# A change to a kernel

A Trainium2 kernel in raw Bass. Each change is traced through the code before it is run; then its result is given, and at the end why.

## The reference

~~~python
import numpy as np
import jax
import jax.numpy as jnp
def _softmax(x, axis=-1):
    return jax.nn.softmax(x, axis=axis)
def _gelu(x):
    return jax.nn.gelu(x, approximate=True)
def _silu(x):
    return jax.nn.silu(x)
def _sigmoid(x):
    return jax.nn.sigmoid(x)
def _layernorm(x, axis=-1, eps=1e-05):
    m = jnp.mean(x, axis=axis, keepdims=True)
    v = jnp.var(x, axis=axis, keepdims=True)
    return (x - m) / jnp.sqrt(v + eps)
def _scatter_add(tgt, idx, src, axis=0):
    return tgt.at[idx].add(src)
def _segment_sum(src, seg, n):
    return jax.ops.segment_sum(src, seg, n)
kernel_name = 'mk_cond_resid_d2_seqx_r2_80887e'
def setup_inputs(seed: int=0):
    np.random.seed(seed)
    _w = jnp.asarray
    def _rec_inputs():
        import jax
        import jax.numpy as jnp
        _rk = jax.random.key(seed)
        x = 0.5 + 0.2887 * jax.random.normal(jax.random.fold_in(_rk, 1), (2, 2048, 512), jnp.float32)
        _lenS = 2048 - jax.random.randint(jax.random.fold_in(_rk, 7), (2,), 0, max(1, 2048 // 4) + 1, jnp.int32)
        _lenS2 = 2048 - jax.random.randint(jax.random.fold_in(_rk, 8), (2,), 0, max(1, 2048 // 4) + 1, jnp.int32)
        condB_zX = jax.random.uniform(jax.random.fold_in(_rk, 11), (2,), jnp.float32, 0.0, 0.983423)
        condB_zY = jax.random.uniform(jax.random.fold_in(_rk, 12), (2,), jnp.float32, 0.0, 0.979075)
        condB_zR = jax.random.uniform(jax.random.fold_in(_rk, 13), (2,), jnp.float32, 0.0, 0.9968)
        itok_B_0_2 = jax.random.randint(jax.random.fold_in(_rk, 14), (2,), 0, 3, jnp.int32)
        return (x, condB_zX, condB_zY, condB_zR, itok_B_0_2)
    x, condB_zX, condB_zY, condB_zR, itok_B_0_2 = _rec_inputs()
    def _L0_cond_setup():
        import jax, jax.numpy as jnp
        import numpy as np
        key = jax.random.key(seed)
        k1, k2, k3, k4 = jax.random.split(key, 4)
        B, H, W = (64, 512, 512)
        return {'y': jax.random.uniform(k1, (B, H, W), dtype=jnp.float32), 'zX': jax.random.uniform(k2, (B, 1), dtype=jnp.float32), 'zY': jax.random.uniform(k3, (B, 1), dtype=jnp.float32), 'zR': jax.random.uniform(k4, (B, 1), dtype=jnp.float32), 'dx': 1, 'dy': 1}
    _L0_cond_all = _L0_cond_setup()
    _L0_cond_in = {k: v for k, v in _L0_cond_all.items() if k in ()}
    del _L0_cond_all
    def _L1_cond_setup():
        import jax, jax.numpy as jnp
        import numpy as np
        NEG_INF = -1e+30
        key = jax.random.key(seed)
        k1, k2, k3, k4, k5 = jax.random.split(key, 5)
        B, S, D, A = (16, 512, 512, 128)
        hidden = jax.random.normal(k1, (B, S, D), dtype=jnp.float32)
        W1 = jax.random.normal(k2, (D, A), dtype=jnp.float32) / np.sqrt(D)
        b1 = jax.random.normal(k3, (A,), dtype=jnp.float32) * 0.01
        v = jax.random.normal(k4, (A,), dtype=jnp.float32) / np.sqrt(A)
        prompt_type_ids = jax.random.randint(k5, (B,), 0, 3, dtype=jnp.int32)
        return {'hidden': hidden, 'W1': W1, 'b1': b1, 'v': v, 'prompt_type_ids': prompt_type_ids}
    _L1_cond_all = _L1_cond_setup()
    _L1_cond_in = {k: v for k, v in _L1_cond_all.items() if k in ('W1', 'b1', 'v')}
    del _L1_cond_all
    return {'x': x, 'condB_zX': condB_zX, 'condB_zY': condB_zY, 'condB_zR': condB_zR, 'itok_B_0_2': itok_B_0_2, 'L1_cond_W1': _L1_cond_in['W1'], 'L1_cond_b1': _L1_cond_in['b1'], 'L1_cond_v': _L1_cond_in['v']}
def reference(x, condB_zX, condB_zY, condB_zR, itok_B_0_2, L1_cond_W1, L1_cond_b1, L1_cond_v):
    import jax
    import jax.numpy as jnp
    def _L0_cond_ref(y, zX, zY, zR, dx, dy):
        import jax, jax.numpy as jnp
        import numpy as np
        yp_x = jnp.pad(y, ((0, 0), (0, 0), (1, 1)), mode='reflect')
        lap_x = (yp_x[:, :, :-2] - 2.0 * y + yp_x[:, :, 2:]) / (dx * dx)
        yp_y = jnp.pad(y, ((0, 0), (1, 1), (0, 0)), mode='reflect')
        lap_y = (yp_y[:, :-2, :] - 2.0 * y + yp_y[:, 2:, :]) / (dy * dy)
        du_dt = zX[:, :, None] * lap_x + zY[:, :, None] * lap_y + zR[:, :, None] * y * (1.0 - y)
        return du_dt
    def _L1_cond_ref(hidden, W1, b1, v, prompt_type_ids):
        import jax, jax.numpy as jnp
        import numpy as np
        NEG_INF = -1e+30
        B, S, D = hidden.shape
        attn_in = jnp.tanh(jnp.einsum('bsd,da->bsa', hidden, W1) + b1)
        scores = jnp.einsum('bsa,a->bs', attn_in, v)
        idx = jnp.arange(S)
        j = idx[:, None]
        l = idx[None, :]
        prefix_m = l <= j
        postfix_m = l >= j
        cloze_m = l != j
        pt = prompt_type_ids[:, None, None]
        mask = jnp.where(pt == 0, prefix_m[None], jnp.where(pt == 1, postfix_m[None], cloze_m[None]))
        masked_scores = jnp.where(mask, scores[:, None, :], NEG_INF)
        p = jax.nn.softmax(masked_scores, axis=-1)
        cnt = jnp.sum(mask, axis=-1).astype(hidden.dtype)
        pooled = jnp.einsum('bjl,bld->bjd', p, hidden) / cnt[..., None]
        return pooled
    x = x + _L0_cond_ref(x, condB_zX[:, None], condB_zY[:, None], condB_zR[:, None], 1, 1)
    x = x + _L1_cond_ref(x, L1_cond_W1, L1_cond_b1, L1_cond_v, itok_B_0_2)
    return x
_drawn_inputs = setup_inputs
def setup_inputs(seed=0):
    import zlib
    import numpy as np
    out = dict(_drawn_inputs(seed))
    spreads = {}
    factors = {}
    for name, (base, spread) in spreads.items():
        noise = np.random.default_rng([zlib.crc32(name.encode()), seed]).standard_normal(out[name].shape)
        drawn = base * np.exp(spread * noise) if base else spread * noise
        out[name] = jnp.asarray(drawn.astype(out[name].dtype))
    for name, factor in factors.items():
        out[name] = (out[name] * factor).astype(out[name].dtype)
    return out
~~~

## The kernel

This version passes the check below. Parts that the changes do not touch are left out, as marked.

~~~python
from contextlib import ExitStack
import concourse.bass as bass
from concourse import mybir
NB = 2
S = 2048
D = 512
A = 128
P = 128
DC = D // P
R = P - 2
KG = 8
GB = 4
FULL = 2 * KG
REST = S - FULL * R
HALF = P // 2
PAIRS = NB * KG + 1
LAST = NB * FULL
TILES = LAST + 1
BIG = 1.0e30
V_MAX = 20.0
CLAMP = 80.0
# ... lines 22 to 27 stand in the diff
    ALU, ACT = mybir.AluOpType, mybir.ActivationFunctionType
    ctx = ExitStack()
    with ctx:
        def sb(name, shape, dt=f32):
            return ctx.enter_context(nc.sbuf_tensor(name, shape, dt))
        def pb(name, shape):
            return ctx.enter_context(nc.psum_tensor(name, shape, f32))
        def sem(name):
            return ctx.enter_context(nc.semaphore(name))
        X1 = sb("X1", [P, TILES, D])
        xin = sb("xin", [P, XS, 2, D])
        XT = sb("XT", [P, S])[:, :]
        lr = sb("lr", [P, 3, 2, D])
        sq = sb("sq", [P, 3, 2, D])
        x1T = sb("x1T", [P, 2, DC, GB * P])
        outs = sb("outs", [P, OS, D])
        hT = sb("hT", [A, GB * P])
        hTz = sb("hTz", [A, P])
        M4 = sb("M4", [P, 2, GB, P])
        Mz = sb("Mz", [P, P])
        ident = sb("ident", [P, P])
# ... lines 49 to 53 left out
        scl = sb("scl", [P, 2])
        nscl = sb("nscl", [P, 2])
        bia = sb("bia", [P, 2])
        W1s = sb("W1s", [P, DC, A])
        vb = sb("vb", [A, 2])
        zrow = sb("zrow", [1, 3, NB])
        vabs = sb("vabs", [A, 1])
        z = sb("z", [P, 3, 3])
        cdia = sb("cdia", [P, 3])
        nzR = sb("nzR", [P, 3])
        one = sb("one", [P, 1])
        spare = sb("spare", [P, 1])
# ... lines 66 to 71 stand in the diff
        tfrow = sb("tfrow", [1, NB])
        tf = sb("tf", [P, NB])
        t = sb("t", [P, 3, NB])
        allow = sb("allow", [P, 3, NB])
        pen = sb("pen", [P, 3, NB])
        cslope = sb("cslope", [P, NB])
        cbase = sb("cbase", [P, NB])
        f = sb("f", [P, 2])
        fasti = sb("fasti", [P, 1], i32)
        srow = xin[:, 0:2, :, :].rearrange("p a b d -> p (a b d)")
        w0 = xin[:, 2:4, :, :].rearrange("p a b d -> p (a b d)")
# ... lines 83 to 85 left out
        den = sq[:, 0:2, :, :].rearrange("p a b d -> p (a b d)")
        tb = lr[:, 2, :, :].rearrange("p a (k d) -> p (a k) d", d=P)
        tbm = sq[:, 2, 0, 0:P]
# ... lines 89 to 95 left out
        tps = pb("tps", [P, 2, D])
        U = pb("U", [P, 2, D])
        hps = pb("hps", [P, D])
        sps = pb("sps", [P, D])
# ... lines 100 to 106 stand in the diff
        s_ti = sem("s_ti")
        s_w = sem("s_w")
        s_rows = sem("s_rows")
        s_zall = sem("s_zall")
        s_col = sem("s_col")
        s_vb = sem("s_vb")
        s_tf = sem("s_tf")
# ... lines 114 to 120 stand in the diff
        s_con = sem("s_con")
        s_pat = sem("s_pat")
        s_scl = sem("s_scl")
        s_nscl = sem("s_nscl")
        s_msk = sem("s_msk")
        s_pool = sem("s_pool")
        s_tri = sem("s_tri")
        s_vabs = sem("s_vabs")
        s_v1 = sem("s_v1")
        s_bia = sem("s_bia")
        s_fast = sem("s_fast")
        s_sq = sem("s_sq")
        s_lr = sem("s_lr")
        s_A = sem("s_A")
# ... lines 135 to 138 left out
        s_sqd = sem("s_sqd")
        s_A0 = sem("s_A0")
        s_sq0 = sem("s_sq0")
        s_lr0 = sem("s_lr0")
        s_sqd0 = sem("s_sqd0")
        s_ev0 = sem("s_ev0")
        s_vert = sem("s_vert")
        s_ev = sem("s_ev")
        s_T = sem("s_T")
        s_xT = sem("s_xT")
        s_h = sem("s_h")
        s_hT = sem("s_hT")
        s_hz = sem("s_hz")
# ... lines 152 to 157 stand in the diff
        s_lc = sem("s_lc")
        s_Lz = sem("s_Lz")
        s_f = sem("s_f")
# ... lines 161 to 166 left out
        s_dg = [sem(f"s_dg{n}") for n in range(NB)]
        s_arg = [sem(f"s_arg{n}") for n in range(NB)]
        s_exp = [sem(f"s_exp{n}") for n in range(NB)]
        s_nat = [sem(f"s_nat{n}") for n in range(NB)]
        s_gst = [sem(f"s_gst{n}") for n in range(NB)]
        block = ctx.enter_context(nc.Block())
        def tiles_of(p):
# ... lines 174 to 179 stand in the diff
            return LAST if j == LAST else GB * (j // GB) + ORDER[j % GB]
        def place(i):
            k, b = divmod(i, GB)
            return b // 2, R * (2 * k + b % 2)
        def bank(j):
            if j < LAST - 2:
                return U[:, j % 2, :]
            return tps[:, 0, :] if j == LAST else xps[:, j % 2, :]
        def carried(j):
            i = in_order(j)
            n, r = place(i)
            if r == R * (FULL - 1):
                return HALF * n, LAST
# ... lines 193 to 197 left out
        def home(p):
            return U if p in (1, 3) else xps
        def gone(p):
            return {1: 0, 2: 1, 3: 2, 4: 3}.get(p, p)
        def loads_of(p, h):
            if p == PAIRS - 1:
                return 4 if h == 0 else 0
            return 3 if p < NB and h == 0 else 1
        def loaded(p, h):
            return 16 * sum(loads_of(q, h) for q in range(p % XS, p + 1, XS))
        def near_loaded(p):
            return 16 * sum(5 if q < NB else 4 for q in ASIDE if q <= p and (aside(q) - aside(p)) % 2 == 0)
        def stored(q):
            return 16 * (len(range(q, TILES, OS)) + (1 if LAST % OS == q else 0))
        @block.sync
        def _(sp):
            def load(p):
                to = xin[:, p % XS, :, :]
                if p >= XS:
                    q = p - XS
                    sp.wait_ge(s_lr, q + 1)
                    if q in ASIDE:
                        sp.wait_ge(s_ux, aside(q))
                    else:
                        sp.wait_ge(s_sq, inside(q))
                        sp.wait_ge(s_A, inside(q))
                if p == PAIRS - 1:
                    for n in range(NB):
                        at = HALF * n
# ... lines 227 to 243 stand in the diff
                    sp.wait_ge(s_ud, m - 2)
                for h, i in enumerate(tiles_of(p)):
                    n, r = place(i)
                    for q in range(2):
                        at = r - 2 + 2 * q
                        sp.dma_start(near[:, m % 2, q, h, :], x[n, at:at + P, :]).then_inc(s_near[m % 2], 16)
            def store(j):
                i = in_order(j)
                src = outs[:, j % OS, :]
                sp.wait_ge(s_o, j + 1)
                if i == LAST:
                    sp.dma_start(out[0, S - REST:S, :], src[1:REST + 1, :]).then_inc(s_store[j % OS], 16)
                else:
                    n, r = place(i)
                    sp.dma_start(out[n, r:r + R, :], src[1:R + 1, :]).then_inc(s_store[j % OS], 16)
# ... lines 259 to 262 left out
            sp.dma_start(W1s[:, :, :], W1.rearrange("(c p) a -> p c a", p=P)).then_inc(s_w, 16)
            load_near(3)
            for p in range(4, 2 * XS - 1):
# ... lines 266 to 268 left out
            for k in range(KG):
                j = GB * (k - 1)
                for h in range(2):
                    p = 2 * k + 2 * XS - 1 + h
# ... lines 273 to 279 left out
            for j in range(GB * (KG - 1), LAST):
                store(j)
            store(LAST)
            for q in range(OS):
                sp.wait_ge(s_store[q], stored(q))
        def x_there(eng, p, h):
            eng.wait_ge(s_x[p % XS][h], loaded(p, h))
        @block.scalar
        def _(act):
            for q, zz in enumerate((zX, zY, zR)):
                act.dma_start(zrow[:, q, :], zz.rearrange("(o n) -> o n", o=1)).then_inc(s_small, 16)
            act.dma_start(rows[:, 0, :], v.rearrange("(o a) -> o a", o=1)).then_inc(s_rows, 16)
            act.dma_start(rows[:, 1, :], b1.rearrange("(o a) -> o a", o=1)).then_inc(s_rows, 16)
            act.dma_start(ti[:, :], itok.rearrange("(o n) -> o n", o=1)).then_inc(s_ti, 16)
# ... lines 294 to 303 stand in the diff
                    x_there(act, p, h)
                if p >= 3:
                    act.wait_ge(s_ev, p - 2)
                nc.scalar.activation(sq[:, p % 3, 0:w, :], xin[:, p % XS, 0:w, :], ACT.Square).then_inc(s_sq, 1)
            def factor_of_x(p):
                n = kind(p)
                for h in range(2):
                    x_there(act, p, h)
                act.wait_ge(s_ev, gone(p))
                act.wait_ge(s_tri, 2)
                nc.scalar.activation(home(p)[:, :, :], xin[:, p % XS, :, :], ACT.Identity,
                                     bias=cdia[:, n:n + 1], scale=nzR[:, n:n + 1]).then_inc(s_u, 1)
# ... lines 316 to 322 stand in the diff
                                     tps[:, i % 2, :].rearrange("p (c t) -> p c t", c=DC), ACT.Copy).then_inc(s_xT, 1)
            def tanh(k):
                act.wait_ge(s_h, k + 2)
                if k >= 1:
                    act.wait_ge(s_s, k)
                if k == 0:
                    act.wait_ge(s_vb, 1)
                nc.scalar.activation(hT[:, :], hps[:, :], ACT.Tanh, bias=vb[:, 1:2]).then_inc(s_hT, 1)
            def tanh_last():
                act.wait_ge(s_hz, 1)
                nc.scalar.activation(hTz[:, :], xps[:, 0, 0:P], ACT.Tanh, bias=vb[:, 1:2]).then_inc(s_hzT, 1)
            def exp(k):
                i = GB * k
# ... lines 336 to 345 stand in the diff
                act.wait_ge(s_e, k + 1)
                if k >= 2:
                    act.wait_ge(s_U, GB * (k - 1))
                if k == 0:
                    act.wait_ge(s_msk, 2)
                for m in range(GB):
                    i = in_order(GB * k + m)
                    nc.scalar.activation(M4[:, k % 2, i - GB * k, :], maskT[:, 0, :], ACT.Copy, scale=e[:, i:i + 1]).then_inc(s_M, 1)
            def weights_last():
                act.wait_ge(s_e, KG + 1)
                nc.scalar.activation(Mz[:, :], maskT[:, 1, :], ACT.Copy, scale=e[:, LAST:TILES]).then_inc(s_M, 1)
            def carry(j):
                at, to = carried(j)
                act.wait_ge(s_U, j + 1)
                act.wait_ge(s_T, to + 1)
                nc.scalar.activation(X1[at:at + 1, to, :], bank(j)[0:1, :], ACT.Copy).then_inc(s_cz, 1)
            def columns():
                act.wait_ge(s_col, 1)
                nc.scalar.activation(vb[:, :], col, ACT.Copy).then_inc(s_vb, 1)
                nc.scalar.activation(vabs[:, :], col[:, 0:1], ACT.Abs).then_inc(s_vabs, 1)
# ... lines 366 to 373 stand in the diff
            def halves_taken():
                act.wait_ge(s_zlast, 2)
                to = cdia[:, 2:3]
                nc.scalar.activation(nzR[:, 2:3], z[:, 2, 2:3], ACT.Copy, scale=-1.0).then_inc(s_cz2, 1)
                nc.scalar.activation(to, z[:, 0, 2:3], ACT.Identity, bias=one[:, 0:1], scale=-2.0).then_inc(s_cz2, 1)
                act.wait_ge(s_cz2, 2)
                nc.scalar.activation(spare[:, :], z[:, 1, 2:3], ACT.Identity, bias=to, scale=-2.0).then_inc(s_cz2, 1)
                act.wait_ge(s_cz2, 3)
                nc.scalar.activation(to, z[:, 2, 2:3], ACT.Identity, bias=spare[:, 0:1], scale=1.0).then_inc(s_cz2, 1)
            def biases():
                act.wait_ge(s_v1, 1)
# ... lines 385 to 404 stand in the diff
                if k == KG - 1:
                    keep_x1T(LAST)
                tanh(k)
                if k + 1 < KG:
                    for i in group(k + 1)[0:2]:
# ... lines 410 to 415 left out
                if 2 * k + 4 in ASIDE:
                    factor_of_x(2 * k + 4)
                if 2 * k + 6 < PAIRS and 2 * k + 6 not in ASIDE:
# ... lines 419 to 424 stand in the diff
                    exp_last()
                if k >= 1 and 2 * k + 4 in ASIDE:
                    carry(j + 2)
                    carry(j + 3)
                if 2 * k + 5 in ASIDE:
                    factor_of_x(2 * k + 5)
                if k >= 1 and 2 * k + 4 not in ASIDE:
                    carry(j + 2)
# ... lines 433 to 438 stand in the diff
            act.dma_start(out[1, S - REST:S, :], outs[HALF + 1:HALF + REST + 1, LAST % OS, :]).then_inc(s_store[LAST % OS], 16)
            act.wait_ge(s_fast, 1)
            short = act.value_load(fasti[0:1, 0:1])
            with act.If(short == 0):
                for n in range(NB):
                    act.wait_ge(s_arg[n], 1)
                    nc.scalar.activation(ab[:, :, :], ab[:, :, :], ACT.Exp).then_inc(s_exp[n], 1)
                    for q, w in enumerate((w0, w1, w2)):
                        act.wait_ge(s_arg[n], 2)
                        nc.scalar.activation(w, w, ACT.Exp).then_inc(s_exp[n], 1)
# ... lines 449 to 462 left out
        def _(pool):
            seq = [0]
            def link(ins):
                seq[0] += 1
                ins.then_inc(s_pool, 1)
# ... lines 468 to 474 stand in the diff
            def left_right(p):
                w = len(tiles_of(p))
                src, to = xin[:, p % XS, 0:w, :], lr[:, p % 3, 0:w, :]
                for h in range(w):
                    x_there(pool, p, h)
                if p >= 3:
                    pool.wait_ge(s_ev, p - 2)
                pool.tensor_tensor(to[:, :, 0:D:D - 1], src[:, :, 1:D - 1:D - 3], src[:, :, 1:D - 1:D - 3], ALU.add)
                pool.tensor_tensor(to[:, :, 1:D - 1], src[:, :, 0:D - 2], src[:, :, 2:D], ALU.add).then_inc(s_lr, 1)
            def above_below(p):
                m = aside(p)
                pool.wait_ge(s_near[m % 2], near_loaded(p))
                pool.wait_ge(s_ev, p - 2)
                pool.tensor_tensor(sq[:, p % 3, :, :], near[:, m % 2, 0, :, :], near[:, m % 2, 1, :, :], ALU.add).then_inc(s_ud, 1)
# ... lines 489 to 492 left out
            pool.memset(one[:, :], 1.0).then_inc(s_one, 1)
            pool.memset(unit, 1.0).then_inc(s_one, 1)
            link(pool.memset(scl[:, 0:1], 1.0))
            link(pool.affine_select(out=scl[:, 0:1], in_=scl[:, 0:1], compare_op=ALU.is_ge, fill=0.0, base=R,
                                    pattern=[[0, 1]], channel_multiplier=-1))
            link(pool.memset(scl[0:1, 0:1], 0.0))
# ... lines 499 to 502 left out
            link(pool.affine_select(out=ident[:, :], in_=ident[:, :], compare_op=ALU.not_equal, fill=1.0, base=0,
# ... lines 504 to 519 left out
            pool.nop().then_inc(s_msk, 1)
            def sums(k):
                for h in range(2):
# ... lines 523 to 525 left out
                    pool.tensor_tensor(cs[:, :, q + 1], cs[:, :, q], e[:, GB * k + h:GB * k + h + 3:2], ALU.add).then_inc(s_cs, 1)
# ... lines 527 to 536 left out
        def _(dve):
# ... lines 538 to 540 left out
                def link(ins):
                    seq[0] += 1
                    ins.then_inc(s, 1)
                    dve.wait_ge(s, seq[0])
# ... lines 545 to 547 left out
            def settings():
                vec.memset(ident[:, :], 0.0).then_inc(s_set, 1)
                vec.memset(offd[:, :], 0.0).then_inc(s_set, 1)
                vec.memset(maskT[:, :, :], 1.0).then_inc(s_set, 1)
                link(vec.memset(scl[:, 1:2], 0.0))
                for n in range(NB):
                    link(vec.memset(scl[HALF * n:HALF * n + REST, 1:2], 1.0))
                    link(vec.memset(scl[HALF * n:HALF * n + 1, 1:2], 0.0))
                    link(vec.memset(scl[HALF * n + REST:HALF * n + REST + 1, 1:2], 1.0))
# ... lines 557 to 559 left out
                vec.nop().then_inc(s_scl, 1)
                for q, (a, b) in enumerate(((1, P), (1, HALF), (HALF + 1, P))):
                    link(vec.tensor_copy(onesC[:, q, a:b], scl[:, 0:1].to_broadcast([P, b - a])))
                link(vec.tensor_copy(cnt[:, :], cnti[:, :]))
                link(vec.tensor_copy(cnt[HALF:P, FULL:FULL + 1], cnt[HALF:P, FULL + 1:FULL + 2]))
                vec.memset(cnt[0:1, :], 1.0).then_inc(s_msk, 1)
            def constants():
                dve.wait_ge(s_zall, 1)
# ... lines 568 to 592 stand in the diff
                    m = aside(p)
                    dve.wait_ge(s_u, m)
                    vec.tensor_tensor(to, to, xin[:, p % XS, :, :], ALU.mult).then_inc(s_ux, 1)
                    dve.wait_ge(s_ux, m)
                    dve.wait_ge(s_ud, m)
                    vec.scalar_tensor_tensor(out=to, in0=sq[:, p % 3, :, :], scalar=z[:, 1, n:n + 1], in1=to,
                                             op0=ALU.mult, op1=ALU.add).then_inc(s_vert, 1)
                    dve.wait_ge(s_vert, m)
                else:
                    m = inside(p)
                    dve.wait_ge(s_A, m)
                    dve.wait_ge(s_sq, m)
                    vec.scalar_tensor_tensor(out=to, in0=sq[:, p % 3, 0:w, :], scalar=nzR[:, n:n + 1], in1=to,
                                             op0=ALU.mult, op1=ALU.add).then_inc(s_sqd, 1)
                    dve.wait_ge(s_sqd, m)
                dve.wait_ge(s_lr, p + 1)
                vec.scalar_tensor_tensor(out=X1[:, 2 * p:2 * p + w, :], in0=lr[:, p % 3, 0:w, :], scalar=z[:, 0, n:n + 1], in1=to,
                                         op0=ALU.mult, op1=ALU.add).then_inc(s_ev, 1)
            def decision():
                dve.wait_ge(s_v1, 1)
                vec.tensor_copy(tf[:, :], tall).then_inc(s_tok, 1)
                link(vec.tensor_scalar(f[:, 0:1], tall[:, 0:1], 0.0, None, ALU.is_equal))
                link(vec.tensor_scalar(f[:, 1:2], tall[:, 1:2], 0.0, f[:, 0:1], ALU.is_equal, ALU.mult))
                vec.tensor_scalar(fasti[:, :], total, V_MAX, f[:, 1:2], ALU.is_le, ALU.mult).then_inc(s_fast, 1)
            def types():
# ... lines 618 to 620 left out
                link(vec.tensor_tensor(t[:, 2, :], t[:, 0, :], t[:, 1, :], ALU.add))
                link(vec.tensor_scalar(t[:, 2, :], t[:, 2, :], -1.0, 1.0, ALU.mult, ALU.add))
                for k, flag in enumerate((1, 0, 2)):
                    link(vec.tensor_scalar(allow[:, k, :], t[:, flag, :], -1.0, 1.0, ALU.mult, ALU.add))
                link(vec.tensor_scalar(pen[:, :, :], allow[:, :, :], BIG, -BIG, ALU.mult, ALU.add))
                link(vec.tensor_tensor(cslope[:, :], t[:, 0, :], t[:, 1, :], ALU.subtract))
                link(vec.tensor_scalar(cbase[:, :], t[:, 1, :], float(S + 1), None, ALU.mult))
                link(vec.scalar_tensor_tensor(out=cbase[:, :], in0=t[:, 2, :], scalar=float(S - 1), in1=cbase[:, :],
                                              op0=ALU.mult, op1=ALU.add))
# ... lines 630 to 636 stand in the diff
                dve.wait_ge(s_L, k + 1)
                if k == KG - 1:
                    dve.wait_ge(s_Lz, 1)
                count = cnt[:, 2 * k:2 * k + 2].rearrange("p (o h) -> p o h", o=1).to_broadcast([P, NB, 2])
                vec.tensor_tensor(sps[:, LN + i:LN + i + GB].rearrange("p (n h) -> p n h", n=NB),
                                  sps[:, LC + i:LC + i + GB].rearrange("p (n h) -> p n h", n=NB), count, ALU.mult).then_inc(s_lc, 1)
                dve.wait_ge(s_lc, k + 1)
                vec.reciprocal(fac[:, i:i + GB], sps[:, LN + i:LN + i + GB]).then_inc(s_f, 1)
            def factors_last():
                dve.wait_ge(s_Lz, 1)
                vec.tensor_tensor(sps[:, LN + LAST:LN + TILES], sps[:, LC + LAST:LC + TILES], cnt[:, FULL:FULL + 1], ALU.mult).then_inc(s_lc, 1)
                dve.wait_ge(s_lc, KG + 1)
                vec.reciprocal(fac[:, LAST:TILES], sps[:, LN + LAST:LN + TILES]).then_inc(s_f, 1)
            def output(j):
                i = in_order(j)
                dve.wait_ge(s_U, j + 1)
                dve.wait_ge(s_f, j // GB + 1)
                if j >= OS:
                    dve.wait_ge(s_store[j % OS], 16 * (j // OS))
                if j < LAST:
                    dve.wait_ge(s_cz, j + 1)
                vec.scalar_tensor_tensor(out=outs[:, j % OS, :], in0=bank(j), scalar=fac[:, i:i + 1], in1=X1[:, i, :],
                                         op0=ALU.mult, op1=ALU.add).then_inc(s_o, 1)
# ... lines 660 to 662 left out
            def ending():
                middle(GB * (KG - 2))
                middle(GB * (KG - 2) + 2)
                factors(KG - 1)
                factors_last()
                for j in range(GB * (KG - 1), TILES):
                    output(j)
# ... lines 670 to 676 stand in the diff
                evict(p)
            for k in range(KG - 1):
                j = GB * (k - 1)
# ... lines 680 to 691 left out
            def general(n):
                lk = glink[n]
                a_f, b_f, a_b, b_b = (ab[:, q, :] for q in range(4))
                def turned(to, full, rest):
                    for h in range(2):
                        lk(vec.transpose(tb[:, :, :], full(h)))
                        for q in range(4):
                            a, b = (1 if q == 0 else 0), (31 if q == 3 else 32)
                            for c in range(4):
                                at = R * h + 32 * q + a - 1
                                cols = to[32 * c:32 * c + 32, 0:FULL * R].rearrange("p (k r) -> p k r", r=2 * R)
                                lk(vec.tensor_copy(cols[:, :, at:at + b - a],
                                                   tb[32 * q:32 * q + 32, :, 32 * c + a:32 * c + b]))
                    lk(vec.transpose(tbm, rest))
                    for c in range(4):
                        q = HALF * n
# ... lines 708 to 714 stand in the diff
                rest = wgt[:, KG * P:KG * P + P]
                lk(vec.tensor_copy(rest, sps[:, LAST:LAST + 1].to_broadcast([P, P])))
                turned(srow, score_columns, rest)
# ... lines 718 to 727 left out
                lk(vec.tensor_scalar(den, src[0], pen[:, 0, n:n + 1], None, ALU.add))
                for q in (1, 2):
                    lk(vec.scalar_tensor_tensor(out=den, in0=src[q], scalar=pen[:, q, n:n + 1], in1=den, op0=ALU.add, op1=ALU.max))
                for q, w in enumerate((w0, w1, w2)):
# ... lines 732 to 735 left out
                for q, w in enumerate((w0, w1, w2)):
                    lk(vec.tensor_scalar(w, w, allow[:, q, n:n + 1], None, ALU.mult))
                lk(vec.memset(mF[:, 0:1], 0.0))
                lk(vec.tensor_tensor_scan(mF[:, 1:S + 1], a_f, b_f, 0.0, ALU.mult, ALU.add))
                lk(vec.memset(mB[:, S:S + 1], 0.0))
                lk(vec.tensor_tensor_scan(mB[:, 0:S][:, ::-1], a_b[:, ::-1], b_b[:, ::-1], 0.0, ALU.mult, ALU.add))
                lk(vec.tensor_tensor(den, w0, mF[:, 0:S], ALU.mult))
                lk(vec.tensor_tensor(wgt, w1, mB[:, 1:S + 1], ALU.mult))
                lk(vec.tensor_tensor(den, den, wgt, ALU.add))
                lk(vec.tensor_tensor(den, den, w2, ALU.add))
                unit = one[:, 0:1].to_broadcast([P, S])
                lk(vec.tensor_tensor_scan(wgt, unit, unit, 0.0, ALU.mult, ALU.add))
# ... lines 748 to 755 left out
                for c in range(DC):
# ... lines 757 to 767 left out
                    lk(vec.tensor_tensor(res[:, 1:S], res[:, 1:S], XT[:, 1:S], ALU.add))
                    lk(vec.tensor_tensor(XT[:, 0:S - 1], w1[:, 0:S - 1], den[:, 1:S], ALU.mult))
                    lk(vec.tensor_tensor(res[:, 0:S - 1], res[:, 0:S - 1], XT[:, 0:S - 1], ALU.add))
                    if c >= 1:
                        dve.wait_ge(s_gst[n], 48 * c)
                    for h in range(2):
# ... lines 774 to 779 left out
                        lk(vec.tensor_tensor(nat[:, h, :, :], nat[:, h, :, :], tiles[:, :, 2 * n + h, cols], ALU.add))
# ... lines 781 to 786 left out
                    lk(vec.tensor_tensor(natm[half, :], natm[half, :], X1[half, LAST, cols], ALU.add))
                    vec.nop().then_inc(s_nat[n], 1)
            decision()
            dve.wait_ge(s_fast, 1)
            short = dve.value_load(fasti[0:1, 0:1])
            with dve.If(short == 0):
                ending()
                types()
                for n in range(NB):
                    general(n)
            with dve.Else():
                ending()
        @block.tensor
        def _(pe):
# ... lines 801 to 807 stand in the diff
                n = kind(p)
                pe.wait_ge(s_tri, max(n + 1, 2))
                if gone(p) >= 1:
                    pe.wait_ge(s_ev, gone(p))
                for h, i in enumerate(tiles_of(p)):
                    x_there(pe, p, h)
# ... lines 814 to 832 stand in the diff
                    last = mm(hps[:, part], W1s[:, c, :], x1T[:, k % 2, c, part], start=(c == 0), stop=(c == DC - 1))
                last.then_inc(s_h, 1)
            def w1_last():
                pe.wait_ge(s_xT, TILES)
                pe.wait_ge(s_ev, PAIRS)
                for c in range(DC):
                    last = mm(xps[:, 0, 0:P], W1s[:, c, :], x1T[:, KG % 2, c, 0:P], start=(c == 0), stop=(c == DC - 1))
# ... lines 840 to 863 stand in the diff
                to = sps[:, LC + LAST:LC + TILES]
                pe.wait_ge(s_cs, 2 * KG + 1)
                mm(to, triC[:, 1, :], e[:, LAST:TILES], start=True, stop=False)
                mm(to, onesC[:, 1, :], cs[:, 0, FULL:FULL + 1], start=False, stop=False)
                mm(to, onesC[:, 2, :], cs[:, 1, FULL:FULL + 1], start=False, stop=True).then_inc(s_Lz, 1)
            def pooled(j):
                i, k = in_order(j), j // GB
                pe.wait_ge(s_M, j + 1)
                if j == 0:
                    pe.wait_ge(s_tri, 3)
                if j == LAST:
                    pe.wait_ge(s_cz, LAST)
# ... lines 876 to 879 left out
                if 2 <= j < LAST - 2:
                    pe.wait_ge(s_o, j - 1)
                weights = Mz[:, :] if j == LAST else M4[:, k % 2, i - GB * k, :]
                mm(bank(j), weights, X1[:, i, :], start=True, stop=True).then_inc(s_U, 1)
            def warm(*widths):
# ... lines 885 to 912 stand in the diff
                if k == KG - 1:
                    turn(LAST)
                if k >= 1:
                    w1_product(k)
                if k == KG - 1:
                    w1_last()
                if k + 1 < KG:
                    for i in group(k + 1)[0:2]:
                        turn(i)
                if k >= 1:
                    pooled(j)
                    pooled(j + 1)
# ... lines 925 to 930 stand in the diff
                if k >= 1:
                    pooled(j + 2)
                    pooled(j + 3)
                lengths(k)
            lengths_last()
            for j in range(GB * (KG - 1), TILES):
                pooled(j)
_INS = ["x", "condB_zX", "condB_zY", "condB_zR", "itok_B_0_2", "L1_cond_W1", "L1_cond_b1", "L1_cond_v"]
def kernel(**inputs):
# ... lines 940 to 948 left out
    out = nc.dram_tensor("out", (NB, S, D), mybir.dt.float32, kind="ExternalOutput").ap()
# ... lines 950 to 952 left out
~~~

## The check

Each version is built for the chip and then run in the instruction-level simulator with its race detector on. The run must end, and the outputs must be finite and agree with the reference within bounds. A version can fail by a data race, a semaphore race, a deadlock, NaN or inf, wrong values, a read of memory that it has not written, or a refusal by the build. The simulator fills memory that was never written with NaN and refuses most reads of bytes that still belong to an earlier tile.

## Change 1, to the kernel above

~~~diff
--- before.py
+++ after.py
@@ -22,6 +22,7 @@
 XS = 4
 OS = 6
 ORDER = (0, 2, 1, 3)
+FIRST = 1
 ASIDE = (3,) + tuple(range(5, 16))
 def build(nc, x, zX, zY, zR, itok, W1, b1, v, out):
     f32, i32 = mybir.dt.float32, mybir.dt.int32
@@ -66,6 +67,7 @@
         cnti = sb("cnti", [P, FULL + 2], i32)
         cnt = sb("cnt", [P, FULL + 2])
         e = sb("e", [P, TILES])
+        sc = sb("sc", [P, LAST])
         cs = sb("cs", [P, NB, FULL + 1])
         fac = sb("fac", [P, TILES])
         ti = sb("ti", [1, NB], i32)
@@ -100,7 +102,7 @@
         LC, LN = 64, 128
         unit = hTz[0:1, :]
         rows = M4[0:1, 1, 0:2, :]
-        zall, zhalf, col = sps[:, 256:262], U[:, 1, 0:6], tps[:, 0, 0:2]
+        zall, col = sps[:, 256:262], tps[:, 0, 0:2]
         total, tall = sps[:, 264:265], sps[:, 265:267]
         s_x = [[sem(f"s_x_slot{k}_{h}") for h in range(2)] for k in range(XS)]
         s_small = sem("s_small")
@@ -114,7 +116,6 @@
         s_tok = sem("s_tok")
         s_set = sem("s_set")
         s_z = sem("s_z")
-        s_zh = sem("s_zh")
         s_zlast = sem("s_zlast")
         s_cz2 = sem("s_cz2")
         s_one = sem("s_one")
@@ -152,6 +153,7 @@
         s_hzT = sem("s_hzT")
         s_s = sem("s_s")
         s_e = sem("s_e")
+        s_sc = sem("s_sc")
         s_M = sem("s_M")
         s_cs = sem("s_cs")
         s_L = sem("s_L")
@@ -174,6 +176,8 @@
             return (2 * p,) if p == PAIRS - 1 else (2 * p, 2 * p + 1)
         def kind(p):
             return 2 if p == PAIRS - 1 else p % 2
+        def turned_as(i):
+            return (i + FIRST) % 2 if i < 2 else i
         def group(k):
             return tuple(range(GB * k, GB * k + GB))
         def in_order(j):
@@ -227,17 +231,14 @@
                         sp.dma_start(to[at:at + REST + 1, 0, :], x[n, S - REST - 1:S, :]).then_inc(s_x[p % XS][0], 16)
                         sp.dma_start(to[at + REST + 1:at + REST + 2, 0, :], x[n, S - 2:S - 1, :]).then_inc(s_x[p % XS][0], 16)
                     return
-                for h, i in enumerate(tiles_of(p)):
-                    n, r = place(i)
+                for h in (FIRST, 1 - FIRST):
+                    n, r = place(2 * p + h)
                     if r == 0:
                         sp.dma_start(to[2:P, h, :], x[n, 1:P - 1, :]).then_inc(s_x[p % XS][h], 16)
+                        sp.dma_start(to[0:1, h, :], x[n, 1:2, :]).then_inc(s_x[p % XS][h], 16)
+                        sp.dma_start(to[1:2, h, :], x[n, 0:1, :]).then_inc(s_x[p % XS][h], 16)
                     else:
                         sp.dma_start(to[:, h, :], x[n, r - 1:r - 1 + P, :]).then_inc(s_x[p % XS][h], 16)
-                for h, i in enumerate(tiles_of(p)):
-                    n, r = place(i)
-                    if r == 0:
-                        sp.dma_start(to[0:1, h, :], x[n, 1:2, :]).then_inc(s_x[p % XS][h], 16)
-                        sp.dma_start(to[1:2, h, :], x[n, 0:1, :]).then_inc(s_x[p % XS][h], 16)
             def load_near(p):
                 m = aside(p)
                 if m > 2:
@@ -294,10 +295,9 @@
             act.wait_ge(s_one, 1)
             nc.scalar.activation(spare[:, :], one[:, :], ACT.Exp)
             def squared_first():
-                x_there(act, 0, 0)
-                nc.scalar.activation(sq[:, 0, 0, :], xin[:, 0, 0, :], ACT.Square).then_inc(s_sq0, 1)
-                x_there(act, 0, 1)
-                nc.scalar.activation(sq[:, 0, 1, :], xin[:, 0, 1, :], ACT.Square).then_inc(s_sq, 1)
+                for h, s_done in ((FIRST, s_sq0), (1 - FIRST, s_sq)):
+                    x_there(act, 0, h)
+                    nc.scalar.activation(sq[:, 0, h, :], xin[:, 0, h, :], ACT.Square).then_inc(s_done, 1)
             def squared(p):
                 w = len(tiles_of(p))
                 for h in range(w):
@@ -316,7 +316,7 @@
             def keep_x1T(i):
                 k = i // GB
                 b = i - GB * k
-                act.wait_ge(s_T, i + 1)
+                act.wait_ge(s_T, turned_as(i) + 1)
                 if k >= 2:
                     act.wait_ge(s_h, k)
                 nc.scalar.activation(x1T[:, k % 2, :, b * P:(b + 1) * P],
@@ -336,10 +336,14 @@
                 act.wait_ge(s_s, k + 1)
                 if k == 0:
                     act.wait_ge(s_bia, 2)
-                nc.scalar.activation(e[:, i:i + GB], sps[:, i:i + GB], ACT.Exp,
+                nc.scalar.activation(e[:, i:i + GB], hps[:, 0:GB], ACT.Exp,
                                      bias=bia[:, 0:1], scale=scl[:, 0:1]).then_inc(s_e, 1)
+            def keep_scores(k):
+                i = GB * k
+                act.wait_ge(s_s, k + 1)
+                nc.scalar.activation(sc[:, i:i + GB], hps[:, 0:GB], ACT.Copy).then_inc(s_sc, 1)
             def exp_last():
-                act.wait_ge(s_s, KG)
+                act.wait_ge(s_s, KG + 1)
                 nc.scalar.activation(e[:, LAST:TILES], sps[:, LAST:TILES], ACT.Exp,
                                      bias=bia[:, 1:2], scale=scl[:, 1:2]).then_inc(s_e, 1)
             def weights(k):
@@ -366,8 +370,8 @@
                 act.wait_ge(s_ti, 16)
                 nc.scalar.activation(tfrow[:, :], ti[:, :], ACT.Copy).then_inc(s_tf, 1)
             def halves():
-                act.wait_ge(s_zh, 1)
-                each = zhalf.rearrange("p (q n) -> p q n", n=NB)
+                act.wait_ge(s_tri, 2)
+                each = zall.rearrange("p (q n) -> p q n", n=NB)
                 for n in range(NB):
                     half = slice(HALF * n, HALF * (n + 1))
                     nc.scalar.activation(z[half, :, 2:3], each[half, :, n:n + 1], ACT.Copy).then_inc(s_zlast, 1)
@@ -385,20 +389,20 @@
                 act.wait_ge(s_nscl, 1)
                 for q in range(2):
                     nc.scalar.activation(bia[:, q:q + 1], total, ACT.Copy, scale=nscl[:, q:q + 1]).then_inc(s_bia, 1)
-            halves()
-            columns()
-            act.wait_ge(s_scl, 1)
-            nc.scalar.activation(nscl[:, :], scl[:, :], ACT.Copy, scale=-1.0).then_inc(s_nscl, 1)
             squared_first()
             squared(1)
+            columns()
+            halves()
             squared(2)
-            biases()
-            halves_taken()
-            for i in (0, 1):
+            for i in (FIRST, 1 - FIRST):
                 keep_x1T(i)
             factor_of_x(3)
             for i in (2, 3):
                 keep_x1T(i)
+            act.wait_ge(s_scl, 1)
+            nc.scalar.activation(nscl[:, :], scl[:, :], ACT.Copy, scale=-1.0).then_inc(s_nscl, 1)
+            biases()
+            halves_taken()
             squared(4)
             for k in range(KG):
                 j = GB * (k - 1)
@@ -419,6 +423,7 @@
                     squared(2 * k + 6)
                 exp(k)
                 if k + 1 < KG:
+                    keep_scores(k)
                     for i in group(k + 1)[2:4]:
                         keep_x1T(i)
                 else:
@@ -433,6 +438,7 @@
                     carry(j + 3)
                 weights(k)
             weights_last()
+            keep_scores(KG - 1)
             for j in range(GB * (KG - 1), LAST):
                 carry(j)
             act.wait_ge(s_o, TILES)
@@ -468,7 +474,7 @@
                 pool.wait_ge(s_pool, seq[0])
             def left_right_first():
                 src, to = xin[:, 0, :, :], lr[:, 0, :, :]
-                for h, s_done in enumerate((s_lr0, s_lr)):
+                for h, s_done in ((FIRST, s_lr0), (1 - FIRST, s_lr)):
                     x_there(pool, 0, h)
                     pool.tensor_tensor(to[:, h, 0:D:D - 1], src[:, h, 1:D - 1:D - 3], src[:, h, 1:D - 1:D - 3], ALU.add)
                     pool.tensor_tensor(to[:, h, 1:D - 1], src[:, h, 0:D - 2], src[:, h, 2:D], ALU.add).then_inc(s_done, 1)
@@ -568,25 +574,29 @@
                 vec.tensor_copy(z[:, :, 0:2], zall.rearrange("p (q n) -> p q n", n=NB)).then_inc(s_z, 1)
                 dve.wait_ge(s_z, 1)
                 to = cdia[:, 0:2]
-                link(vec.tensor_tensor(to, z[:, 0, 0:2], z[:, 1, 0:2], ALU.add))
-                link(vec.scalar_tensor_tensor(out=to, in0=to, scalar=-2.0, in1=z[:, 2, 0:2], op0=ALU.mult, op1=ALU.add))
-                link(vec.tensor_scalar(to, to, 1.0, None, ALU.add))
+                link(vec.scalar_tensor_tensor(out=to, in0=z[:, 0, 0:2], scalar=-2.0, in1=z[:, 2, 0:2], op0=ALU.mult, op1=ALU.add))
+                link(vec.scalar_tensor_tensor(out=to, in0=z[:, 1, 0:2], scalar=-2.0, in1=to, op0=ALU.mult, op1=ALU.add))
                 dve.wait_ge(s_con, 1)
             def tridiagonal(n):
                 by = U[:, 0, n * P:(n + 1) * P]
-                link(vec.tensor_scalar(by, ident[:, :], cdia[:, n:n + 1], None, ALU.mult))
+                if n == 0:
+                    link(vec.scalar_tensor_tensor(out=by, in0=ident[:, :], scalar=cdia[:, n:n + 1], in1=ident[:, :],
+                                                  op0=ALU.mult, op1=ALU.add))
+                else:
+                    link(vec.tensor_scalar(by, ident[:, :], cdia[:, n:n + 1], None, ALU.mult))
                 vec.scalar_tensor_tensor(out=tri[:, n, :], in0=offd[:, :], scalar=z[:, 1, n:n + 1], in1=by,
                                          op0=ALU.mult, op1=ALU.add).then_inc(s_tri, 1)
             def evict_first():
-                for h in range(2):
-                    dve.wait_ge(s_A if h else s_A0, 1)
-                    dve.wait_ge(s_sq if h else s_sq0, 1)
+                for h, s_in, s_two, s_sum, s_part, s_done in ((FIRST, s_A0, s_sq0, s_lr0, s_sqd0, s_ev0),
+                                                              (1 - FIRST, s_A, s_sq, s_lr, s_sqd, s_ev)):
+                    dve.wait_ge(s_in, 1)
+                    dve.wait_ge(s_two, 1)
                     vec.scalar_tensor_tensor(out=xps[:, h, :], in0=sq[:, 0, h, :], scalar=nzR[:, 0:1], in1=xps[:, h, :],
-                                             op0=ALU.mult, op1=ALU.add).then_inc(s_sqd if h else s_sqd0, 1)
-                    dve.wait_ge(s_sqd if h else s_sqd0, 1)
-                    dve.wait_ge(s_lr if h else s_lr0, 1)
+                                             op0=ALU.mult, op1=ALU.add).then_inc(s_part, 1)
+                    dve.wait_ge(s_part, 1)
+                    dve.wait_ge(s_sum, 1)
                     vec.scalar_tensor_tensor(out=X1[:, h, :], in0=lr[:, 0, h, :], scalar=z[:, 0, 0:1], in1=xps[:, h, :],
-                                             op0=ALU.mult, op1=ALU.add).then_inc(s_ev if h else s_ev0, 1)
+                                             op0=ALU.mult, op1=ALU.add).then_inc(s_done, 1)
             def evict(p):
                 w, n, to = len(tiles_of(p)), kind(p), home(p)[:, 0:len(tiles_of(p)), :]
                 if p in ASIDE:
@@ -630,7 +640,7 @@
             def first_carries():
                 for n in range(NB):
                     i = 2 * n
-                    dve.wait_ge(s_T, i + 1)
+                    dve.wait_ge(s_T, turned_as(i) + 1)
                     vec.memset(X1[0:1, i, :], 0.0).then_inc(s_c, 1)
             def factors(k):
                 i = GB * k
@@ -670,7 +680,8 @@
             settings()
             constants()
             tridiagonal(0)
-            link(vec.tensor_scalar(nzR[:, 0:2], z[:, 2, 0:2], -1.0, None, ALU.mult))
+            link(vec.tensor_scalar(nzR[:, 0:2], zall[:, 4:6], -1.0, None, ALU.mult))
+            link(vec.tensor_scalar(cdia[:, 0:2], cdia[:, 0:2], 1.0, None, ALU.add))
             tridiagonal(1)
             evict_first()
             for p in range(1, 4):
@@ -708,7 +719,7 @@
                         lk(vec.tensor_copy(to[32 * c:32 * c + 32, FULL * R:S - 1], tbm[q:q + 32, 32 * c + 1:32 * c + 32]))
                         lk(vec.tensor_copy(to[32 * c:32 * c + 32, S - 1:S], tbm[q + 32:q + 64, 32 * c:32 * c + 1]))
                 wide = wgt[:, 0:KG * P].rearrange("p (k d) -> p k d", d=P)
-                col = sps[:, 0:LAST].rearrange("p (k b) -> p k b", b=GB)
+                col = sc[:, :].rearrange("p (k b) -> p k b", b=GB)
                 def score_columns(h):
                     lk(vec.tensor_copy(wide, col[:, :, 2 * n + h:2 * n + h + 1].to_broadcast([P, KG, P])))
                     return wide
@@ -801,7 +812,7 @@
             mm = nc.tensor.matmul
             def stencil_first():
                 pe.wait_ge(s_tri, 1)
-                for h, s_done in enumerate((s_A0, s_A)):
+                for h, s_done in ((FIRST, s_A0), (1 - FIRST, s_A)):
                     x_there(pe, 0, h)
                     mm(xps[:, h, :], tri[:, 0, :], xin[:, 0, h, :], start=True, stop=True).then_inc(s_done, 1)
             def stencil(p):
@@ -814,19 +825,21 @@
                     last = mm(home(p)[:, h, :], tri[:, n, :], xin[:, p % XS, h, :], start=True, stop=True)
                 last.then_inc(s_A, 1)
             def turn(i):
-                if i == 0:
+                if i == FIRST:
                     pe.wait_ge(s_ev0, 1)
                 else:
                     pe.wait_ge(s_ev, i // 2 + 1)
                 if i >= 2:
-                    pe.wait_ge(s_xT, i - 1)
+                    pe.wait_ge(s_xT, turned_as(i - 2) + 1)
+                else:
+                    pe.wait_ge(s_vabs, 1)
                 for c in range(DC):
                     last = nc.tensor.transpose(tps[:, i % 2, c * P:(c + 1) * P], X1[:, i, c * P:(c + 1) * P], ident[:, :])
                 last.then_inc(s_T, 1)
             def w1_product(k, part=slice(0, GB * P)):
                 pe.wait_ge(s_xT, GB * k + part.stop // P)
                 if k >= 1:
-                    pe.wait_ge(s_hT, k)
+                    pe.wait_ge(s_sc, k)
                 else:
                     pe.wait_ge(s_w, 16)
                 for c in range(DC):
@@ -840,24 +853,24 @@
                 last.then_inc(s_hz, 1)
             def scores(k):
                 pe.wait_ge(s_hT, k + 1)
-                if k >= 1:
-                    pe.wait_ge(s_f, k)
-                else:
-                    pe.wait_ge(s_bia, 2)
-                if k == KG - 1:
-                    pe.wait_ge(s_fast, 1)
-                for b, i in enumerate(group(k)):
-                    last = mm(sps[:, i:i + 1], hT[:, b * P:(b + 1) * P], vb[:, 0:1], start=True, stop=True)
-                if k == KG - 1:
-                    pe.wait_ge(s_hzT, 1)
-                    last = mm(sps[:, LAST:TILES], hTz[:, :], vb[:, 0:1], start=True, stop=True)
+                for b in range(GB):
+                    last = mm(hps[:, b:b + 1], hT[:, b * P:(b + 1) * P], vb[:, 0:1], start=True, stop=True)
                 last.then_inc(s_s, 1)
+            def scores_last():
+                pe.wait_ge(s_hzT, 1)
+                pe.wait_ge(s_f, KG - 1)
+                pe.wait_ge(s_fast, 1)
+                mm(sps[:, LAST:TILES], hTz[:, :], vb[:, 0:1], start=True, stop=True).then_inc(s_s, 1)
             def lengths(k):
                 i = GB * k
                 to = sps[:, LC + i:LC + i + GB]
                 pe.wait_ge(s_e, KG + 1 if k == KG - 1 else k + 1)
-                pe.wait_ge(s_msk, 2)
                 pe.wait_ge(s_cs, 2 * k + 2)
+                if k >= 1:
+                    pe.wait_ge(s_f, k)
+                else:
+                    pe.wait_ge(s_msk, 2)
+                    pe.wait_ge(s_bia, 2)
                 mm(to, triC[:, 0, :], e[:, i:i + GB], start=True, stop=False)
                 mm(to, onesC[:, 0, :], cs[:, :, 2 * k:2 * k + 2], start=False, stop=True).then_inc(s_L, 1)
             def lengths_last():
@@ -885,28 +898,25 @@
                 for w in widths:
                     mm(hps[:, 0:w], one[:, 0:1].to_broadcast([P, P]), one[:, 0:1].to_broadcast([P, w]), start=True, stop=True)
             pe.wait_ge(s_one, 2)
-            warm(448, 384)
+            warm(448, 448, 64)
             pe.wait_ge(s_small, 48)
             mm(zall, unit, zrow[:, :, :], start=True, stop=True).then_inc(s_zall, 1)
-            mm(zhalf, unit, zrow[:, :, :], start=True, stop=True).then_inc(s_zh, 1)
             warm(192)
+            stencil_first()
             pe.wait_ge(s_rows, 32)
             mm(col[:, 0:1], rows[:, 0, :], one[0:1, 0:1], start=True, stop=True)
             mm(col[:, 1:2], rows[:, 1, :], one[0:1, 0:1], start=True, stop=True).then_inc(s_col, 1)
-            warm(128)
-            stencil_first()
-            pe.wait_ge(s_z, 1)
-            pe.wait_ge(s_vabs, 1)
-            pe.wait_ge(s_tf, 1)
-            mm(total, one[:, 0:1].to_broadcast([A, P]), vabs[:, :], start=True, stop=True)
-            mm(tall, unit, tfrow[:, :], start=True, stop=True).then_inc(s_v1, 1)
             stencil(1)
-            for i in (0, 1):
+            for i in (FIRST, 1 - FIRST):
                 turn(i)
             stencil(2)
             for i in (2, 3):
                 turn(i)
             w1_product(0, slice(0, 2 * P))
+            pe.wait_ge(s_zlast, 2)
+            pe.wait_ge(s_tf, 1)
+            mm(total, one[:, 0:1].to_broadcast([A, P]), vabs[:, :], start=True, stop=True)
+            mm(tall, unit, tfrow[:, :], start=True, stop=True).then_inc(s_v1, 1)
             w1_product(0, slice(2 * P, GB * P))
             for k in range(KG):
                 j = GB * (k - 1)
@@ -925,6 +935,8 @@
                 if 2 * k + 4 < PAIRS and 2 * k + 4 not in ASIDE:
                     stencil(2 * k + 4)
                 scores(k)
+                if k == KG - 1:
+                    scores_last()
                 if k + 1 < KG:
                     for i in group(k + 1)[2:4]:
                         turn(i)
~~~

### Trace

1. Hunks in order.
   - `FIRST = 1` is new. `sc` [P, 32] is new in SBUF. `zhalf` in U bank 1 and `s_zh` go, and `s_sc` comes. `turned_as` maps 0 to 1, 1 to 0, and others to themselves.
   - `load` issues half 1 first, with the row fixes directly after their main DMA.
   - `squared_first`, `left_right_first`, `stencil_first` and `evict_first` take half 1 first. `keep_x1T`, `turn` and `first_carries` use `turned_as`.
   - Scores move from `sps` to `hps[:, 0:4]`, and `keep_scores` copies them to `sc`. `scores_last` is split off. `lengths` takes over the `s_f` and `s_bia` waits.
   - `halves` reads `zall` after `s_tri` 2. The setup order on ACT and PE changes, and warm widths change.
   - `cdia` is built without its +1, which is added later. `nzR` is read from `zall`.
   - `general` reads `sc`.

2. Loads. For p=0, `place(1)` gives r=126 and `place(0)` gives r=0. Half 1 makes one DMA and half 0 makes three, on rows 2..127, 0 and 1. `loads_of` gives 1 and 3, so the thresholds are 16 and 48. p=1 is alike. From p=2 on, r is not 0 and each half has one. `load(4)` waits `s_lr`, `s_sq` and `s_A` for pair 0, and each is now raised by half 0, the second issued. Every earlier half-1 access sits ahead of it on its own engine (ACT, Pool, PE). ACT, and PE in its MATMULs, are FIFO in the Trainium skill's "TensorE: Matmul & The Clock Gate". Pool's halves stay on each core's own partitions.

3. Constants. `cdia` is zR-2zX, then minus 2zY, each step linked. `tridiagonal(0)` computes ident*cdia+ident, which restores the +1. Then `cdia[:, 0:2]` gains 1.0, linked, before `tridiagonal(1)` multiplies without the extra ident. For n=2 the ACT chain already has bias `one`. Could `factor_of_x` read the old `cdia` or an unwritten `nzR`? It waits `s_tri` 2, and both linked writes precede that increment. Each new DVE operand set has at most one PSUM input.

4. `zall` bank (sps). The DVE reads are the `z` copy and the new `nzR` read, both linked or waited before `tridiagonal(1)`. `halves` waits `s_tri` 2, so ACT and DVE do not meet in that bank. PE lost `pe.wait_ge(s_z, 1)` before `total`, but now has `pe.wait_ge(s_zlast, 2)`, which follows `halves` and therefore the DVE reads too. `evict_first` works in xps. `unit` aliases `hTz`, which after the memset of `unit` is written only by `tanh_last`, long after `tall`.

5. `col` bank (tps 0). The column products now follow `stencil_first`. `turn(1)` goes to bank 1 and `turn(0)` to bank 0, both after `s_vabs` 1. The `vb` read precedes `vabs` on ACT's FIFO. `columns` also contains the `s_ti` wait and the `s_tf` increment.

6. Setup cycle? ACT runs squared 0 and 1 (loads only), then columns (`s_col`: PE after `stencil_first`, DVE after `tridiagonal(0)`), then halves (`s_tri` 2). None of those DVE steps printed waits on ACT. Then keep 1 and 0 need turns 1 and 0, which need `s_ev0` and `s_ev` 1. PE: `stencil(1)` waits `s_ev` 1, the turns follow, and w1 half one waits `s_xT` 2. `total` needs `s_zlast` and `s_tf`, both earlier on ACT. `factor_of_x(3)` needs `s_ev` 2. Keeps 2 and 3 follow turns 2 and 3, and PE reaches those before `total`. `biases` then needs `s_v1`, which PE issues before waiting for `s_xT` 4, and that is already given. `s_nscl` precedes `biases` on ACT. No cycle.

7. Turn counts. `turn(1)` brings `s_T` to 1 and `turn(0)` to 2. `keep_x1T(1)` waits 1 and `keep_x1T(0)` waits 2, leaving `s_xT` 1 then 2. `turn(2)` overwrites bank 0 after `s_xT` 2, and `turn(3)` overwrites bank 1 after `s_xT` 1. `turn(4)` waits 3, as before. `w1_product(0, 0:2P)` needs 2, so both halves are there. `first_carries` zeroes a row of X1 tile 0 after `s_T` 2, which is exactly `turn(0)`. For `carry(0)`, `to`=1 waits 2, which covers `turn(1)`. For `LAST` nothing changes.

8. Half order in `evict_first`. The first tuple uses `s_A0`, `s_sq0`, `s_lr0` with h=1, matching all three producers. It writes `X1[:, 1]` and raises `s_ev0`, and `turn(FIRST)` waits on that. The second tuple raises `s_ev`, which `turn(0)` waits on. The two xps banks are distinct, so PE filling half 0 does not meet DVE on half 1.

9. `hps` reuse. tanh(k) reads all of `hps` and raises `s_hT` to k+1. `scores(k)` waits for that and then writes columns 0..3. exp(k) waits `s_s` k+1, and `keep_scores(k)` follows it on ACT. `w1_product(k+1)` waits `s_sc` k+1. k=0: `s_sc` 1 before w1(1). k=3: 4 before w1(4). k=6: 7 before w1(7). Keep 7 comes after `weights_last`, when no printed PE line writes `hps` again. The old `s_hT` wait is implied, since exp follows tanh on ACT. The score groups each use start=True on single columns, so cleared bits harm nothing.

10. `sps` after the move. `lengths(0)` waits `s_bia` 2, after ACT's last `total` reads. `lengths(k)` waits `s_f` k, after `factors(k-1)`. `ending` holds only factors 7 and last, so factors 0..6 come before `decision`. `scores_last` waits `s_f` 7 and `s_fast`, so the DVE reads of `total` and `tall` are over. `exp_last` waits `s_s` 9: eight groups plus the last. `lengths(7)` waits `s_e` 9, hence after `exp_last`. Columns 264..266 are never overwritten by lengths (64..96) or LN (128..160). Does waiting on `s_fast` stall exp(7)? `scores(7)` already raised `s_s` to 8.

11. `sc` in `general`. No printed DVE line waits on `s_sc`; is the read ordered after `keep_scores(7)`? ACT issues that copy before `carry(28)` to `carry(31)`. `output(31)` inside `ending` waits `dve.wait_ge(s_cz, j + 1)`, that is 32, which only `carry(31)` completes, and ACT is strict FIFO. The same code shape is used where an uncounted edge write of `lr` precedes the counted one. All 32 columns are written: 8 groups of 4 at i=4k. The view "(k b)" with b=2n+h matches `place`.

12. Space and counts. `sc` adds 128 bytes per partition. The full total cannot be formed, because allocations are left out. One semaphore leaves and one arrives. Warm widths of at most 448 fit a bank, and `w1_product(0)` overwrites them. The lines placing `tridiagonal(2)` are left out. Of its inputs, the `cdia` column comes from `halves_taken`, which ACT reaches needing no more than `s_ev` 2.

13. Weighing. No fault was found in values, banks or waits. The riskiest new access is the DVE read of `sc`, closed by the `s_cz` 32 wait in `output(31)`. Next comes `hps` shared by products and scores, closed by `pe.wait_ge(s_sc, k)`. The remaining risk lies in unseen lines. The forecast is that the version passes.

Verdict before the run: it passes the check (chance of passing: 87 in 100).

### Result

The version passed the check. It also gave the right result on a Trainium2 chip.

## Why change 1 passed

A near version gave wrong values:

~~~text
output 0 (2, 2048, 512): relative error 2.090e-01 (under 2e-2 is asked for); farthest at (1, 0, 400): 0.825861930847168 for -1.8503260612487793
~~~

From that version to this one:

~~~diff
--- before.py
+++ after.py
@@ -580,5 +580,5 @@
             def tridiagonal(n):
                 by = U[:, 0, n * P:(n + 1) * P]
-                if n < 2:
+                if n == 0:
                     link(vec.scalar_tensor_tensor(out=by, in0=ident[:, :], scalar=cdia[:, n:n + 1], in1=ident[:, :],
                                                   op0=ALU.mult, op1=ALU.add))
~~~

The easiest place to break is the +1 of the residual `x + du_dt`, which must enter each diagonal once. `constants` now builds `cdia` as zR - 2zX - 2zY. `tridiagonal(0)` supplies the 1 through `ident*cdia + ident`. Then `link(vec.tensor_scalar(cdia[:, 0:2], cdia[:, 0:2], 1.0, None, ALU.add))` adds it to both columns, for `factor_of_x` and for `tridiagonal(1)`. So the second matrix must use the plain product, and `if n == 0:` ensures that.

With `if n < 2:` the n = 1 matrix gets `cdia + 1` on its diagonal when `cdia` already holds the 1. Every x1 value built through it is then too large by x. Of the odd pairs only p = 1 is outside `ASIDE`, and its tiles 2 and 3 are rows 0 to 251 of batch 1. The message's farthest point (1, 0, 400) lies there; its 2.090e-01 is the relative error it reports for output 0. These values also enter batch 1's scores and pooling, so other rows may shift as well. The even pairs take `tri[:, 0]`, the `cdia` factor or, for the last pair (p = 16), `tri[:, 2]`, and the changed line alters none of these. The governing rule is arithmetic from the code and the reference. The order is fixed by `link` between the +1 and `tridiagonal(1)`.

The trace in hindsight. The forecast was right. Step 3 decided it: it followed `cdia` without the 1, the 1 restored by `ident` for n = 0, and the linked +1 "before `tridiagonal(1)` multiplies without the extra ident", exactly what the near version breaks. Two details are false, without effect on the forecast. Step 6 says that `stencil(1)` waits `s_ev` 1, but `gone(1)` is 0, so it skips that wait and waits only `s_tri` 2 and its loads; `stencil(2)` is the one that waits `s_ev` 1. Step 2 says that from p=2 on each half has one load, but the last pair, p = 16, has four in half 0 and none in half 1. Step 12 rested on left-out lines for the place of `tridiagonal(2)` and for the space total, and step 2 took the value of `inside(0)` from an unseen helper. The pass settles that the build found room and that the simulator met no cycle or race on the paths it executed, including on `hps` and the moved `zall` reads. The separate chip run settles only that its result was right.

To carry over. When a constant term is moved out of a shared coefficient and added back later, check for each consumer, including each branch on the index, that it reads the coefficient before or after the addition and counts the term exactly once.
